# A change to a kernel

A Trainium2 kernel in raw Bass. Each change is traced through the code before it is run; then its result is given, and at the end why.

## The inputs

From the reference program:

~~~python
kernel_name = 'mk_flamingo_gated_d2_seqx_r8_3856e9'
~~~

The reference program's inputs, by name, type and shape:

~~~text
x: float32 [4, 256, 256]
ctx_512: float32 [4, 256, 64]
mask_SxS2_bk1: bool [256, 256]
mask_BxS2_bf0: bool [4, 256]
g_xattn: float32 [2]
g_ffn: float32 [2]
L0_xattn_Wq: float32 [64, 64]
L0_xattn_bq: float32 [64]
L0_xattn_Wk: float32 [64, 64]
L0_xattn_bk: float32 [64]
L0_ffn_router_w: float32 [8, 256]
L0_ffn_shared_gate: float32 [176, 256]
L0_ffn_shared_up: float32 [176, 256]
L0_ffn_shared_down: float32 [256, 176]
L0_ffn_w_gate: float32 [8, 176, 256]
L0_ffn_w_up: float32 [8, 176, 256]
L0_ffn_w_down: float32 [8, 256, 176]
L1_xattn_Wq: float32 [2048, 256]
L1_xattn_w_kc_q: float32 [16, 128, 192]
L1_xattn_w_kc_kv: float32 [16, 128, 64]
L1_xattn_W_qr: float32 [16, 192, 64]
L1_xattn_W_kr: float32 [16, 64, 64]
L1_xattn_Wo: float32 [256, 2048]
L1_ffn_Wr: float32 [256, 8]
L1_ffn_Wg: float32 [8, 256, 256]
L1_ffn_Wu: float32 [8, 256, 256]
L1_ffn_Wd: float32 [8, 256, 256]
~~~

## The kernel

This version passes the check below. Parts that the changes do not touch are left out, as marked.

~~~python
from contextlib import ExitStack
import numpy as np
import concourse.bass as bass
from concourse import mybir
ALU = mybir.AluOpType
ACT = mybir.ActivationFunctionType
F32 = mybir.dt.float32
F32R = mybir.dt.float32r
BF16 = mybir.dt.bfloat16
U8 = mybir.dt.uint8
U32 = mybir.dt.uint32
I32 = mybir.dt.int32
AX = mybir.AxisListType
P = 128
B, S, H = 4, 256, 256
T = S // P
HC = H // P
DC = 64
NE = 8
I0 = 176
J0 = NE * I0 // P
NH = 16
NP = NH // 2
KD, CQ, R = 128, 192, 64
# ... lines 25 to 32 left out
SORTED = NE + MORE
# ... lines 34 to 36 left out
def take(stage, n=1):
    while n != 0:
        if next(stage, "over") == "over":
            assert n is None
            return
        n = n and n - 1
def spread(a, n, b, m):
    for _, s in sorted([((i + 0.5) / n, 0) for i in range(n)] + [((i + 0.5) / m, 1) for i in range(m)]):
        take((a, b)[s])
def run_all(attn0, fold, keys, ffn0, attn1, ffn1_head, weights, plan, tiles):
    scores, fo, f, ks, a = attn0(), fold(), ffn0(0), keys(), None
    take(scores, 2)
    take(f)
    take(scores)
    take(f)
    take(fo)
    take(scores)
# ... lines 54 to 64 stand in the diff
    for b in range(B - 1):
        before, a = a, attn1(b)
        if before:
            take(before)
# ... lines 69 to 89 left out
        spread(a, NP + 1, f, 3)
        spread(a, 12, f, J0 + 1 - 3)
        spread(a, 2, f, NE + 2)
    before, a, heads, w, p, t = a, attn1(B - 1), [ffn1_head(b) for b in range(B)], weights(), plan(), tiles()
# ... lines 94 to 109 left out
    spread(a, 1 + NP + 1, w, 2)
# ... lines 111 to 118 left out
    for _ in range(3):
# ... lines 120 to 141 left out
def flamingo(nc, d, out):
    ctx = ExitStack()
    with ctx:
# ... lines 145 to 148 left out
        ident = sb("ident", [P, P])
# ... lines 150 to 157 left out
        bq0 = sb("bq0", [DC, 1])
        bk0 = sb("bk0", [DC, 1])
        SG = 2 * I0 + NE
        wr1 = sb("wr1", [P, HC, NE])
# ... lines 162 to 169 stand in the diff
        veps = sb("veps", [P, B, T])
        rstd = sb("rstd", [P, B, T])
        f = sb("f", [P, 2, T, H])
        fT = sb("fT", [P, 2, HC, S])
        fTb = sb("fTb", [P, HC, S], BF16)
# ... lines 175 to 180 left out
        at = sb("at", [P, T, 8], U32)
# ... lines 182 to 190 left out
        negm = sb("negm", [P, T, NH])
        negmT = sb("negmT", [NH // 2, S], F32R)
# ... lines 193 to 206 left out
        first = sb("first", [P, 2, NE])
# ... lines 208 to 222 left out
        owner = sb("owner", [1, MORE])
        w_at = sb("w_at", [1, 16], I32)
        fold_space = ExitStack()
        def folding(name, shape):
# ... lines 227 to 239 stand in the diff
        NXIN = 4
        Qm = sb("Qm", [P, 8, S], F32R)
        xin = Qm[:, 0:NXIN].bitcast(F32)
        xT = Qm[:, NXIN:8].rearrange("p (n a) s -> p n a s", n=2)
# ... lines 244 to 246 left out
        ctxn = passing("ctxn", [P, T, NH, DC])
        ctxs = passing("ctxs", [P, 2, NP, S], F32R)
        f2s = passing("f2s", [P, 2, HC * S], F32R)
        Qs = passing("Qs", [P, 2, NP, S], F32R)
        Mq = passing("Mq", [P, 2, HC, NH * DC], F32R)
        w_sgu = passing("w_sgu", [P, HC, SG])
        w_sd = passing("w_sd", [P, 2, H])
        NW, ND = HC * NE * I0, len(PIECES) * H
        late = passing("late", [P, 2 * NW + ND], BF16)
        wg0, wu0 = (late[:, n * NW:(n + 1) * NW].rearrange("p (c n) -> p c n", c=HC) for n in range(2))
# ... lines 257 to 266 left out
        gu_all = passing("gu_all", [P, J0 * 2 * S], BF16)
        gu = gu_all[:, :].rearrange("p (j a s) -> p j a s", j=J0, a=2)
# ... lines 269 to 275 left out
        egh = passing("egh", [P, 2 * J0 * S], BF16)
        egh32 = egh[:, :].bitcast(F32)
        eg, he = (egh[:, n * J0 * S:(n + 1) * J0 * S].rearrange("p (j s) -> p j s", j=J0) for n in range(2))
# ... lines 279 to 282 left out
        f3s = sb("f3s", [P, 2, HC * S], F32R)
# ... lines 284 to 291 left out
        def w1_gu(e, part, c):
            return (NE - 1 - e) * WE + (2 * part + c) * 512
        def w1_d(e, part, i):
            return (NE - 1 - e) * WE + 2048 + (2 * part + i) * H
        def w1_matrix(e, m, part):
            if m == 2:
                return W1[:, w1_d(e, part, 0):w1_d(e, part, 0) + IC * H].rearrange("p (c i) -> p c i", c=IC)
            at = w1_gu(e, part, 0)
            return W1[:, at:at + 1024].rearrange("p (c a i) -> p c a i", c=HC, a=2)[:, :, m]
        bank = [ctx.enter_context(nc.psum_tensor(f"bank{i}", [P, 512], F32)) for i in range(8)]
        def rows(bk):
            return bk[:].rearrange("p (t h) -> p t h", t=T)
# ... lines 304 to 310 stand in the diff
        ld_ga = [sem(f"ld_ga_{n}") for n in range(NGA)]
        ld_qm = [sem(f"ld_qm_{n}") for n in range(2)]
        zeroed = sem("zeroed")
# ... lines 314 to 317 left out
        S_ = {}
        for n in ("neg_half_set mask_f mask_sum var_eps rstd_ready "
                  "rope_step kT_ready k_hi k_split stats_done fx_ready f0_ready f2_ready f3_ready zero_set perm_set qk_sb qk_ready s0_ready "
# ... lines 321 to 327 stand in the diff
            S_[n] = sem(n)
        cnt = {}
        def done(ins, name, k=1):
            cnt[name] = cnt.get(name, 0) + k
            ins.then_inc(S_[name], k)
        def own(eng, name):
            eng.wait_ge(S_[name], cnt[name])
        def loaded(eng, *names):
            for n in names:
                eng.wait_ge(ld[n], n_ld[n])
        block = ctx.enter_context(nc.Block())
        def load(eng, dst, src, name):
            n_ld[name] += 16
            eng.dma_start(dst, src).then_inc(ld[name], 16)
        FILLS0 = J0 + NE
        def wait_fill0(pe, b, i):
            n = b * FILLS0 + i - 2
            if n >= 0:
                pb, k = divmod(n, FILLS0)
                if k < J0:
                    pe.wait_ge(S_["gu_sb"], pb * J0 + k + 1)
                else:
                    pe.wait_ge(S_["de_sb"], pb * NE + k - J0 + 1)
# ... lines 351 to 353 left out
        FILL_Q, FILL_S, FILL_ST, FILLS1 = 1, 5, 5 + NH, 5 + 2 * NH
        def bank1(b, i):
            return bank[5 + (b * FILLS1 + i) % 2]
        def wait_fill1(pe, b, i):
            n = b * FILLS1 + i - 2
            if n >= 0:
                pb, k = divmod(n, FILLS1)
# ... lines 361 to 363 left out
                elif k < FILL_S:
                    n = 4 * pb + k - FILL_Q + 1
                    pe.wait_ge(S_["q_split" if last else "q_full"], 2 * n if last else n)
                elif k < FILL_ST:
                    pe.wait_ge(S_["m_ready"], NH * pb + k - FILL_S + 1)
                else:
                    pe.wait_ge(S_["p_ready"], NH * pb + k - FILL_ST + 1)
# ... lines 371 to 373 left out
        def wait_full(eng, b, i):
            n = SPLITS * b + i - 2
            if n >= 0:
                pb, k = divmod(n, SPLITS)
# ... lines 378 to 384 left out
        def bank_v(b, pr):
            return bank[(7, 4)[pr % 2 if b < B - 1 else 0]]
# ... lines 387 to 393 left out
        def bank_s0(b):
            return bank[(2, 7)[b % 2]]
        def bank_k(n):
# ... lines 397 to 406 stand in the diff
            return bank[i % 2]
        def bank_g(i):
            return bank[2 + i % 2]
# ... lines 410 to 415 left out
        def w1_free(eng, e):
            if e < 5:
                eng.wait_ge(S_["w_used"], 8 * B)
            elif e == 5:
                eng.wait_ge(S_["q_ready"], 4 * B)
            else:
                eng.wait_ge(S_["sT_ready"], NH * B)
# ... lines 423 to 429 left out
        def _(sp):
            load(sp, cxT, d["cxT"], "attn0")
            load(sp, wq0[:], d["wq0T"], "attn0")
            load(sp, wk0[:], d["wk0T"], "attn0")
            load(sp, bq0[:], d["bq0"], "attn0")
            load(sp, bk0[:], d["bk0"], "attn0")
            xv = d["x"].rearrange("b (t p) h -> p b t h", p=P)
            for b in range(B):
                load(sp, x[:, b], xv[:, b], "x")
            load(sp, ident[:], d["ident"], "ident")
            load(sp, ids[:], d["ids"].to_broadcast([P, NE]), "ident")
            load(sp, w_sgu[:, :, 0:I0], d["sgT"].rearrange("(c p) n -> p c n", p=P), "shared")
            load(sp, w_sgu[:, :, I0:2 * I0], d["suT"].rearrange("(c p) n -> p c n", p=P), "shared")
# ... lines 443 to 456 stand in the diff
            load(sp, w_kv[:], d["kkv"], "kkv_wo")
# ... lines 458 to 464 stand in the diff
            load(sp, starts[:], d["starts"], "sort")
            load(sp, first[:], d["first"], "sort")
            sp.wait_ge(S_["zero_set"], 1)
            sp.dma_start(xs.rearrange("(n p) h -> p n h", p=P), zero[:, None, :].to_broadcast([P, SORTED, H])).then_inc(zeroed, 16)
            def load_w1(k):
                e, m = divmod(k, 3)
# ... lines 471 to 474 left out
            def queries_in(b, n):
                sp.wait_ge(S_["q_hi"], 8 * b + 2 * (n + 1))
                if n >= 2:
                    sp.wait_ge(S_["sT_ready"], NH * b + 4 * (n - 1))
                elif b:
                    sp.wait_ge(S_["sT_ready"], NH * b)
                for par in range(2):
                    at = 4 * (n % 2) + 2 * par
                    sp.dma_start(Qm[0:DC, at:at + 2].bitcast(F32),
                                 Qs[DC * par:DC * par + DC, par, 2 * n:2 * n + 2].bitcast(F32)).then_inc(ld_qm[n % 2], 16)
            def maxima_in(b, n):
                sp.wait_ge(S_["mT_sb"], 2 * b + n // 2 + 1)
                at = 4 * (n % 2)
                sp.dma_start(Qm[DC:DC + 1, at:at + 4].bitcast(F32), negmT[at:at + 4, None, :].bitcast(F32)).then_inc(ld_qm[n % 2], 16)
            def load_x(i):
                if i == 0:
                    sp.wait_ge(S_["perm_set"], 2)
                    sp.wait_ge(scattered, 16 * 2 * T * NS)
                    sp.wait_ge(S_["sT_ready"], NH * B)
# ... lines 494 to 544 left out
        def _(pool):
# ... lines 546 to 587 left out
            def gather():
                for par in range(2):
                    pool.wait_ge(y_out[par], 16 * ((SORTED + 1 - par) // 2))
# ... lines 591 to 638 left out
            for n, b in enumerate(LN_ORDER):
# ... lines 640 to 663 left out
                if n == B - 2:
                    pool.wait_ge(S_["s0_masked"], 2 * B)
                    load(pool, wd0, d["wd0T"].rearrange("n p h -> p n h"), "wd0")
            gather()
        @block.scalar
        def _(act):
            def attn0():
                loaded(act, "mask")
                done(act.activation(tgate[:], gates[:], ACT.Tanh), "act_const")
                loaded(act, "ident")
                done(act.activation(ident_b[:], ident[:], ACT.Copy), "act_const")
# ... lines 675 to 682 left out
                done(act.activation(Kl[DC:DC + 1, :], ident[DC:DC + 1, DC:DC + 1].to_broadcast([1, B * S]), ACT.Copy), "act_const")
                yield
            def ffn0(b):
# ... lines 686 to 690 left out
                done(act.activation(flat(fT[:, 0]), bank[0][:], ACT.Copy), "fT0_sb")
# ... lines 692 to 702 left out
                if b >= 1:
                    act.wait_ge(S_["w_used"], 8 * b)
                else:
                    act.wait_ge(S_["mask_sum"], B)
                done(act.activation(hsT[:, 0], bank[0][:, 0:S], ACT.Copy, scale=0.5), "hsT_sb")
                done(act.activation(hsT[0:I0 - P, 1], bank[0][0:I0 - P, S:2 * S], ACT.Copy, scale=0.5), "hsT_sb")
                yield
                if b == 0:
                    act.wait_ge(S_["s0_ready"], B)
                    act.wait_ge(S_["mask_f"], 2)
                    own(act, "act_const")
                if b >= 1:
                    act.wait_ge(S_["he_ready"], J0 * b)
                for j in range(J0):
                    act.wait_ge(S_["gu_ready"], b * J0 + j + 1)
                    done(act.activation(flat(gu[:, j]), bank0(b, j)[:], ACT.Copy), "gu_sb")
# ... lines 719 to 721 left out
                    done(act.activation(eg[:, j], eg[:, j], ACT.Copy, bias=1.0), "eg_ready")
                    yield
                yield
                for n in range(8):
                    m = 8 * b + n
                    act.wait_ge(S_["d_ready"], m + 1)
                    if m >= 2:
                        act.wait_ge(S_["cde_ready"], 2 * (m - 1))
                    done(act.activation(flat(de[:, m % 2]), bank0(b, J0 + n)[:], ACT.Copy), "de_sb")
# ... lines 731 to 734 left out
            def keys():
                yield
                for n in range(2):
                    act.wait_ge(S_["kT_ready"], n + 1)
                    for lo in (0, DC):
# ... lines 740 to 765 stand in the diff
                    done(act.activation(flat(Go[:, 0, 2 * n:2 * n + 2]), bank_go(n)[:], ACT.Copy), "g_hi")
                    yield
            def attn1(b):
                yield
# ... lines 770 to 772 left out
                done(act.activation(f2s[:, 0], bank1(b, 0)[:], ACT.Copy), "f2_hi")
                yield
                def copy_max(g):
# ... lines 776 to 779 left out
                    done(act.activation(negmT[:], bank[7][0:NP, g * S:(g + 1) * S], ACT.Copy), "mT_sb")
                for n in range(4):
                    act.wait_ge(S_["q_ready"], 4 * b + n + 1)
                    if b >= 1 and n == 0:
                        act.wait_ge(S_["sT_ready"], NH * b)
                    for par in range(2):
                        half = slice(DC * par, DC * par + DC)
                        done(act.activation(flat(Qs[half, par, 2 * n:2 * n + 2]), bank1(b, FILL_Q + n)[half, :], ACT.Copy), "q_hi")
                    if b < B - 1:
                        done(act.activation(wait_full(act, b, n), bank1(b, FILL_Q + n)[:], ACT.Copy), "q_full")
                    yield
                for k in range(NP):
                    if k == NP // 2:
                        copy_max(0)
# ... lines 794 to 800 stand in the diff
                        act.wait_ge(S_["sT_ready"], n + 1)
                        if n >= 3:
                            act.wait_ge(S_["pv_ready"], n - 2)
# ... lines 804 to 806 left out
                    if h >= 7 and (h - 7) % 4 == 0:
# ... lines 808 to 811 left out
                        done(act.activation(flat(ctxs[:, 0, 2 * k:2 * k + 2]), bank_c(b)[:], ACT.Copy), "cT_hi")
                        if b < B - 1:
                            done(act.activation(wait_full(act, b, 4 + k), bank_c(b)[:], ACT.Copy), "cT_full")
                    if h < NH + 3:
# ... lines 816 to 818 left out
            def ffn1_head(b):
# ... lines 820 to 823 left out
                else:
                    act.wait_ge(S_["w_used"], 8 * B)
                done(act.activation(flat(fT[:, 0]), bank_head(b)[:], ACT.Copy), "fT3_sb")
                if b == NS:
                    done(act.activation(f3s[:, 0], bank_head(b)[:], ACT.Copy), "f3_hi")
# ... lines 829 to 832 left out
            def weights():
                for e in range(NE):
                    w1_free(act, e)
                    for m in range(3):
                        k = 3 * e + m
                        w1_loaded(act, k)
                        done(act.activation(w1_matrix(e, m, 0), w_in[:, k % NWIN].rearrange("p (c i) -> p c i", c=IC), ACT.Copy), "w1_hi")
# ... lines 840 to 842 left out
            def tiles():
                def lead_x(i):
# ... lines 845 to 847 left out
                    done(act.activation(xT[:, i % 2, 0], bank_x(i)[:, 0:HC * P], ACT.Copy), "xT_hi")
# ... lines 849 to 851 left out
                for s in range(TILES + 3):
# ... lines 853 to 859 left out
                    if 2 <= s < SORTED + 2:
# ... lines 861 to 864 left out
                        done(act.activation(y[:, i % 2], bank_d(i)[:, 0:H], ACT.Copy), "y_sb")
                    if s + 2 < SORTED:
                        lead_x(s + 2)
                    if 1 <= s < TILES + 1:
# ... lines 869 to 872 left out
                        done(act.activation(hTs[:, i % 2, 0], bank_h(i), ACT.Copy), "hT1_hi")
# ... lines 874 to 877 left out
        def _(pe):
# ... lines 879 to 904 left out
            def ffn0(b):
                yield
                pe.wait_ge(S_["f0_ready"], 2 * (b + 1))
                if b == 0:
                    loaded(pe, "ident")
# ... lines 910 to 916 left out
                if b == 0:
                    loaded(pe, "shared")
                else:
                    pe.wait_ge(S_["y_sum"], b)
                    if b >= 2:
                        ctx_left(pe, 4 * (b - 1))
                for t in range(T):
                    for c in range(HC):
# ... lines 925 to 930 left out
                for t in range(T):
                    pe.transpose(bank[0][:, t * P:(t + 1) * P], hs[:, t, 0:P], ident[:])
                for t in range(T):
                    ins = pe.transpose(bank[0][0:I0 - P, S + t * P:S + (t + 1) * P], hs[:, t, P:I0], ident[:])
# ... lines 935 to 937 left out
                loaded(pe, "wg0", "wu0")
                for j in range(J0):
# ... lines 940 to 944 left out
                    for a, w in enumerate((wg0, wu0)):
                        for c in range(HC):
# ... lines 947 to 950 left out
                def weigh(n):
# ... lines 952 to 956 left out
                    pe.wait_ge(S_["cde_ready"], 2 * (m + 1))
                    for a in range(2):
                        ins = pe.matmul(o, ident_b[:], cde[:, m % 2, a], start=False, stop=(q == 3 and a == 1))
                    done(ins, "w_used")
                yield
                loaded(pe, "wd0")
                pe.wait_ge(S_["act_const"], 3)
                pe.wait_ge(S_["hsT_sb"], 2 * (b + 1))
                pe.wait_ge(S_["he_ready"], J0 * (b + 1))
                for n in range(8):
                    t, q = n // 4, n % 4
                    bk = wait_fill0(pe, b, J0 + n)
                    for a in range(2):
                        ps = [(i, j) for i, (e, j, _, _) in enumerate(PIECES) if e == 2 * q + a]
# ... lines 971 to 973 left out
                    done(ins, "d_ready")
# ... lines 975 to 978 left out
                    weigh(n)
                    yield
                yield
# ... lines 982 to 1046 stand in the diff
                        pe.wait_ge(S_["g_lo"], 1)
                    for j in range(2):
                        for par in range(2):
                            h = 2 * (2 * n + j) + par
                            ins = pe.matmul(bank_go(n)[par * DC:(par + 1) * DC, j * H:(j + 1) * H], w_kv[:, h], w_o[:, h],
                                            start=True, stop=True)
                    done(ins, "g_fold")
                    yield
            def output(b, t, pr):
                if (t, pr) == (0, 0):
                    pe.wait_ge(S_["cT_lo"], 4 * (b + 1))
                    pe.wait_ge(S_["ctx_ready"], NP * (b + 1))
                for k, (pc, pg) in enumerate(PARTS):
                    ins = pe.matmul(bank[4][:, t * H:(t + 1) * H], ctxs[:, pc, pr, t * P:(t + 1) * P], Go[:, pg, pr],
                                    start=(pr == 0 and k == 0), stop=(pr == NP - 1 and k == 2))
                if (t, pr) == (T - 1, NP - 1):
                    done(ins, "o_ready")
            def attn1(b):
                kb = slice(b * S, (b + 1) * S)
# ... lines 1066 to 1072 stand in the diff
                pe.wait_ge(S_["f2_lo"], b + 1)
                for n in range(4):
                    bk = wait_fill1(pe, b, FILL_Q + n)
                    for j in range(2):
                        pr = 2 * n + j
                        steps = [(c, pm, pf) for c in range(HC) for pm, pf in PARTS]
                        for k, (c, pm, pf) in enumerate(steps):
                            ins = pe.matmul(bk[:, j * S:(j + 1) * S], Mq[:, pm, c, pr * P:(pr + 1) * P],
# ... lines 1081 to 1083 left out
                def turn_max(g):
                    pe.wait_ge(S_["m_ready"], NH * b + NP * (g + 1))
                    if b and g == 0:
                        pe.wait_ge(S_["ctx_ready"], NP * b)
                    for t in range(T):
                        ins = pe.transpose(bank[7][0:NP, g * S + t * P:g * S + (t + 1) * P], negm[:, t, g * NP:(g + 1) * NP], ident[:])
                    done(ins, "mT_ready")
                for h in range(NH):
                    par, pr = h % 2, h // 2
                    bk = wait_fill1(pe, b, FILL_S + h)
                    pe.wait_ge(S_["q_split"], 8 * b + 2 * (pr // 2 + 1))
                    for t in range(T):
                        ins = pe.matmul(bk[:, t * S:(t + 1) * S], Qs[:, par, pr, t * P:(t + 1) * P], Kh[:, kb],
# ... lines 1097 to 1105 left out
                def scores_T(h):
                    par, pr = h % 2, h // 2
# ... lines 1108 to 1110 left out
                    for t in range(T):
                        o = bk[:, t * S:(t + 1) * S]
                        kt = slice(b * S + t * P, b * S + (t + 1) * P)
                        pe.matmul(o, Kh[:, kt], Qs[:, par, pr], start=True, stop=False)
                        ins = pe.matmul(o, Kl[0:DC + 1, kt], Qm[0:DC + 1, qm_at(h)], start=False, stop=True)
                    done(ins, "sT_ready")
                def values(h):
                    n = NH * b + h
# ... lines 1119 to 1124 left out
                    if h == 2:
                        if b == B - 1:
                            pe.wait_ge(S_["ctx_ready"], m)
                        elif b:
                            pe.wait_ge(S_["x3_ready"], b)
                    for t in range(T):
                        for lt in range(T):
                            at, frm = (h % 2 * T + t) * P, (b * T + lt) * (DC + 1)
                            ins = pe.matmul(bank_v(b, h // 2)[:, at:at + P], pT[:, n % 3, lt, t * P:(t + 1) * P], kv_all[:, frm:frm + P],
                                            start=(lt == 0), stop=(lt == 1))
                    done(ins, "pv_ready")
                def turn_ctx(k):
# ... lines 1137 to 1141 left out
                    elif b == B - 1:
# ... lines 1143 to 1145 left out
                    for j in range(2):
                        for t in range(T):
                            pr = 2 * k + j
# ... lines 1149 to 1208 left out
            def tiles():
                more = []
                def turn_x(i):
# ... lines 1212 to 1214 left out
                    elif i == 1:
                        pe.wait_ge(S_["de_sb"], NE * B)
# ... lines 1217 to 1221 left out
                def read_table():
                    pe.wait_ge(S_["table_ready"], 1)
                    _, vs = nc.values_load_multi_w_load_instructions(
# ... lines 1225 to 1232 left out
                def x_of(i, px, c):
                    if i < SORTED:
                        return xT[:, i % 2, px, c * P:(c + 1) * P]
                    at = c * S + (i - SORTED) % T * P
                    return f3s[:, px, at:at + P]
                def gate_up(i):
# ... lines 1239 to 1243 left out
                    if i == 0:
                        pe.wait_ge(S_["de_sb"], NE * B)
                    elif i == 1:
                        pe.wait_ge(S_["y_sum"], B)
# ... lines 1248 to 1290 left out
        def _(dve):
# ... lines 1292 to 1311 left out
            def attn0():
# ... lines 1313 to 1332 left out
                def add(b):
                    k = b % 2
                    dve.wait_ge(S_["exp0"], 2 * (b + 1))
                    dve.wait_ge(S_["act_const"], 1)
# ... lines 1337 to 1396 left out
            def choose(lgs, b):
# ... lines 1398 to 1409 left out
                done(dve.tensor_copy(at_f[:], at[:, :, 0:2]), "router_step")
# ... lines 1411 to 1423 left out
            def ffn0(b):
                if b:
                    dve.wait_ge(S_["fT0_ready"], b)
                    own(dve, "y_sum")
# ... lines 1428 to 1430 left out
                if b:
                    dve.wait_ge(S_["gu_ready"], J0 * b)
# ... lines 1433 to 1446 left out
                for j in range(J0):
                    dve.wait_ge(S_["eg_ready"], J0 * b + j + 1)
                    with nc.allow_low_precision(reason="the reference rounds each step of this sigmoid to bfloat16"):
                        done(dve.reciprocal(eg[:, j], eg[:, j]), "e1")
                    if b and j == 0:
                        dve.wait_ge(S_["d_ready"], NE * b)
# ... lines 1453 to 1455 left out
                    if j < J0 - 1:
                        yield
                own(dve, "e1")
                weigh_up(J0 - 1)
                yield
                for n in range(8):
# ... lines 1462 to 1464 left out
                    dve.wait_ge(S_["de_sb"], m + 1)
                    if m >= 2:
                        dve.wait_ge(S_["w_used"], m - 1)
                    for a in range(2):
                        done(dve.tensor_scalar(cde[:, m % 2, a], de[:, m % 2, a], comb[:, t, 2 * q + a:2 * q + a + 1], None, ALU.mult),
                             "cde_ready")
                yield
                yield
                dve.wait_ge(S_["w_used"], 8 * (b + 1))
                done(dve.tensor_tensor(f[:, 0], rows(bank[3]), f[:, 0], ALU.add), "y_sum")
                own(dve, "y_sum")
# ... lines 1476 to 1479 left out
            def keys():
                yield
                for n in range(2):
                    dve.wait_ge(S_["k_hi"], 2 * n + 2)
                    done(dve.tensor_tensor(Kl[0:DC, n * 512:(n + 1) * 512], bank_k(n)[0:DC, :],
# ... lines 1485 to 1494 stand in the diff
                    done(dve.tensor_tensor(flat(Go[:, 1, 2 * n:2 * n + 2]), bank_go(n)[:], flat(Go[:, 0, 2 * n:2 * n + 2]).bitcast(F32),
                                           ALU.subtract), "g_lo")
                    yield
# ... lines 1498 to 1502 left out
            def attn1(b):
# ... lines 1504 to 1508 left out
                done(dve.tensor_tensor(f2s[:, 1], bank1(b, 0)[:], f2s[:, 0].bitcast(F32), ALU.subtract), "f2_lo")
                yield
                for n in range(4):
# ... lines 1512 to 1514 left out
                    for par in range(2 if b == B - 1 else 0):
                        hi = slice(DC * par, DC * par + DC)
                        lo = slice(DC * (1 - par), DC * (1 - par) + DC)
                        done(dve.tensor_tensor(flat(Qs[lo, par, 2 * n:2 * n + 2]), pb[hi, :],
                                               flat(Qs[hi, par, 2 * n:2 * n + 2]).bitcast(F32), ALU.subtract), "q_split")
# ... lines 1520 to 1522 left out
                for h in range(NH):
                    dve.wait_ge(S_["s_ready"], NH * b + h + 1)
# ... lines 1525 to 1530 left out
                def split_ctx(k):
# ... lines 1532 to 1534 left out
                    done(dve.tensor_tensor(flat(ctxs[:, 1, 2 * k:2 * k + 2]), bank_c(b)[:],
                                           flat(ctxs[:, 0, 2 * k:2 * k + 2]).bitcast(F32), ALU.subtract), "cT_lo")
                for h in range(NH + 4):
                    if h >= 3 and h % 2 and h <= NH + 1:
                        pr = (h - 3) // 2
                        m = NP * b + pr
                        dve.wait_ge(S_["pv_ready"], 2 * (m + 1))
                        if b and pr == 0:
                            dve.wait_ge(S_["cT_ready"], 4 * b)
                        if b == 0 and pr == 0:
                            dve.wait_ge(S_["g_fold"], 4)
                        o = bank_v(b, pr)[:].rearrange("p (a t c) -> p a t c", a=2, t=T)
                        done(dve.reciprocal(rden[:, m % 2], o[:, :, :, DC]), "pv_step")
                        own(dve, "pv_step")
                        done(dve.tensor_tensor(ctxn[:, :, 2 * pr:2 * pr + 2].rearrange("p t a d -> p a t d"), o[:, :, :, 0:DC],
# ... lines 1550 to 1552 left out
                    if h == NH + 3:
                        split_ctx(3)
                    if h < NH + 3:
# ... lines 1556 to 1559 left out
            def ffn1_head(b):
# ... lines 1561 to 1563 left out
                elif b == NS:
                    own(dve, "y_sum")
                normalise(b, f3_of(b), "f3_ready")
                yield
                if b == NS:
                    dve.wait_ge(S_["f3_hi"], 1)
                    done(dve.tensor_tensor(f3s[:, 1], bank_head(b)[:], f3s[:, 0].bitcast(F32), ALU.subtract), "f3_lo")
# ... lines 1571 to 1617 left out
            def tiles():
# ... lines 1619 to 1623 left out
                def add(n):
                    bt, k = divmod(n, 2)
                    b, t = divmod(bt, T)
# ... lines 1627 to 1630 left out
                def add_dense(n):
                    e, t = divmod(n, T)
# ... lines 1633 to 1643 left out
                for s in range(TILES + 3):
# ... lines 1645 to 1657 left out
                    if 1 <= s < TILES + 1:
# ... lines 1659 to 1662 left out
                        done(dve.tensor_tensor(hTs[:, i % 2, 1], bank_h(i), hTs[:, i % 2, 0].bitcast(F32), ALU.subtract), "hT1_lo")
# ... lines 1664 to 1681 left out
def down_pieces(w_down):
    rows = w_down.transpose(0, 2, 1).reshape(J0, P, H)
    out = np.zeros((len(PIECES), P, H), w_down.dtype)
    for n, (_, j, lo, hi) in enumerate(PIECES):
        out[n, lo:hi] = rows[j, lo:hi]
    return out
def kernel(**inputs):
# ... lines 1689 to 1692 left out
    arrays = {
        "x": i["x"], "ctx_512": i["ctx_512"], "cxT": i["ctx_512"].reshape(B * S, DC).T,
        "mask_s": i["mask_SxS2_bk1"], "mask_k": i["mask_BxS2_bf0"].reshape(1, B * S),
        "g": np.stack([i["g_xattn"], i["g_ffn"]]),
        "wq0T": i["L0_xattn_Wq"].T, "wk0T": i["L0_xattn_Wk"].T,
        "bq0": i["L0_xattn_bq"].reshape(DC, 1), "bk0": i["L0_xattn_bk"].reshape(DC, 1),
        "sgT": i["L0_ffn_shared_gate"].T, "suT": i["L0_ffn_shared_up"].T, "rwT": i["L0_ffn_router_w"].T,
# ... lines 1700 to 1706 stand in the diff
        "kkv": i["L1_xattn_w_kc_kv"].transpose(1, 0, 2), "woT": i["L1_xattn_Wo"].T,
        "L1_ffn_Wr": i["L1_ffn_Wr"], "L1_ffn_Wg": i["L1_ffn_Wg"], "L1_ffn_Wu": i["L1_ffn_Wu"], "L1_ffn_Wd": i["L1_ffn_Wd"],
        "ident": np.eye(P, dtype=np.float32), "ids": np.arange(NE, dtype=np.float32)[None], "cos": cos, "sin": sin,
        "tri": np.broadcast_to(P * np.tril(np.ones((NE, NE), np.float32), -1), (P, NE, NE)),
        "steps": np.broadcast_to(P * np.arange(1, 2 * NS, dtype=np.float32), (P, 2 * NS - 1)),
        "starts": np.broadcast_to(P * np.arange(MORE, dtype=np.float32), (P, MORE)),
        "first": np.broadcast_to(P * np.stack([np.arange(NE, dtype=np.float32), NE - 1 - np.arange(NE, dtype=np.float32)]), (P, 2, NE)),
# ... lines 1714 to 1722 left out
~~~

## The check

Each version is built for the chip and then run in the instruction-level simulator with its race detector on. The run must end, and the outputs must be finite and agree with the reference within bounds. A version can fail by a data race, a semaphore race, a deadlock, NaN or inf, wrong values, a read of memory that it has not written, or a refusal by the build. The simulator fills memory that was never written with NaN and refuses most reads of bytes that still belong to an earlier tile.

## Change 1, to the kernel above

~~~diff
--- before.py
+++ after.py
@@ -54,11 +54,10 @@
     take(f)
     take(scores)
     take(f)
-    take(fo)
+    take(fo, 3)
     take(f)
     take(fo)
-    spread(f, J0 + 1, fo, 6)
-    take(fo, 2)
+    spread(f, J0 + 1, fo, 5)
     take(ks, None)
     spread(f, NE + 2, fo, 4)
     take(fo, None)
@@ -162,8 +161,7 @@
         Go = sb("Go", [P, 2, NP, H], F32R)
         probs = sb("probs", [P, 3 * T * S])
         pT = probs[:, :].rearrange("p (n t s) -> p n t s", n=3, t=T)
-        ea_s = [probs[:, n * 512:(n + 1) * 512] for n in range(2)]
-        eb_s = [probs[:, 1024 + n * H:1024 + (n + 1) * H] for n in range(2)]
+        As = [probs[:, n * 512:(n + 1) * 512] for n in range(2)]
         x = sb("x", [P, B, T, H])
         stats = sb("stats", [P, T, 6])
         mv = sb("mv", [P, B, T, 2])
@@ -227,13 +225,13 @@
             return fold_space.enter_context(nc.sbuf_tensor(name, shape, F32))
         w_q = folding("w_q", [P, NH, H])
         w_o = folding("w_o", [P, NH, H])
-        w_kq = folding("w_kq", [P, NH, CQ])
+        w_kqa = folding("w_kqa", [P, NH, KD])
+        w_kqb = folding("w_kqb", [P, NP, KD])
         w_qra = folding("w_qra", [P, NH, R])
         w_qrb = folding("w_qrb", [P, NP, R])
         w_kr = folding("w_kr", [P, NP, DC])
         w_kv = folding("w_kv", [P, NH, DC])
-        f_s = folding("f_s", [P, 2, H])
-        mt_s = folding("mt_s", [P, 2, H])
+        Bs = [folding(f"Bs{n}", [P, 512]) for n in range(2)]
         fold_space.close()
         NWIN = 4
         w_in = sb("w_in", [P, NWIN, IC * H])
@@ -304,7 +302,7 @@
         def flat(ap):
             return ap.rearrange("p a b -> p (a b)")
         ld = {n: sem("ld_" + n) for n in ("ident", "x", "cx", "attn0", "mask", "shared", "wg0", "wu0", "wd0",
-                                          "qr_kr", "kq_0", "kq_1", "wq_0", "wq_1", "kkv_wo", "ffn1", "sort")}
+                                          "qr", "kr", "kq_0", "kq_1", "wq_0", "wq_1", "kkv_wo", "ffn1", "sort")}
         n_ld = {n: 0 for n in ld}
         ld_w1 = [sem(f"ld_w1_{n}") for n in range(NWIN)]
         ld_xin = [sem(f"ld_xin_{n}") for n in range(NXIN)]
@@ -321,7 +319,7 @@
                   "s0_masked max0 exp0 attn0_step x1_ready x2_ready x3_ready half_set w1_hi w1_lo "
                   "fT0_ready fT2_ready fT3_ready fT0_sb f2_hi f2_lo q_full cT_full fT3_sb fTb_ready su_ready gu_ready gu_sb eg_exp eg_ready e1 he_ready "
                   "router_step router_sb router_exp th_ready hs_ready hsT_ready hsT_sb "
-                  "d_ready de_sb cde_ready w_used y_sum e_fold ea_sb eb_sb f_fold f_sb mt_fold mt_sb m_fold m_hi m_lo g_fold g_hi g_lo act_const "
+                  "d_ready de_sb cde_ready w_used y_sum a_fold a_sb b_fold b_sb m_fold m_hi m_lo g_fold g_hi g_lo act_const "
                   "q_ready q_hi q_split s_ready m_ready mT_ready mT_sb sT_ready p_ready pv_ready ctx_ready pv_step "
                   "cT_ready cT_hi cT_lo o_ready r1_ready chosen_ready rank_ready plan_step slots_ready table_ready wk_ready "
                   "xT_ready xT_hi xT_lo f3_hi f3_lo comb_ready gu1_ready t1_ready v1_ready h1_ready hT1_ready hT1_hi hT1_lo d1_ready y_sb acc_ready sum_ready").split():
@@ -397,10 +395,12 @@
             return bank[4 + n]
         def bank_go(n):
             return bank[(6, 7, 5)[n % 3]]
-        def fold_out():
-            return bank[7][:, 0:H].rearrange("p (c k) -> p c k", c=HC)
-        def m_of(part, pr):
-            return Mq[:, part, :, pr * P:(pr + 1) * P]
+        def bank_m(n):
+            return bank[(4, 7)[n % 2]]
+        def bank_b(par):
+            return bank[5 + par]
+        def m_of(part, n):
+            return Mq[:, part, n % 2, n // 2 * 512:(n // 2 + 1) * 512]
         def bank_c(b):
             return bank[0 if b < B - 1 else 4]
         def bank_x(i):
@@ -443,14 +443,14 @@
             load(sp, w_sgu[:, :, 2 * I0:SG], d["rwT"].rearrange("(c p) n -> p c n", p=P), "shared")
             load(sp, w_sd[:, 0, :], d["sdT"][0:P, :], "shared")
             load(sp, w_sd[0:I0 - P, 1, :], d["sdT"][P:I0, :], "shared")
+            load(sp, w_qra[:], d["qra"], "qr")
+            load(sp, w_qrb[:], d["qrb"], "qr")
             for g in range(2):
-                hs8 = slice(8 * g, 8 * g + 8)
-                load(sp, w_kq[:, hs8], d["kq"][:, hs8], f"kq_{g}")
-                load(sp, w_q[:, hs8], d["wq"][:, hs8], f"wq_{g}")
-                if g == 0:
-                    load(sp, w_qra[:], d["qra"], "qr_kr")
-                    load(sp, w_qrb[:], d["qrb"], "qr_kr")
-                    load(sp, w_kr[:], d["kr"], "qr_kr")
+                load(sp, w_kqa[:, 8 * g:8 * g + 8], d["kqa"][:, 8 * g:8 * g + 8], f"kq_{g}")
+                load(sp, w_kqb[:, 4 * g:4 * g + 4], d["kqb"][:, 4 * g:4 * g + 4], f"kq_{g}")
+            load(sp, w_kr[:], d["kr"], "kr")
+            for g in range(2):
+                load(sp, w_q[:, 8 * g:8 * g + 8], d["wq"][:, 8 * g:8 * g + 8], f"wq_{g}")
             load(sp, cx, d["ctx_512"].rearrange("b (t p) c -> p (b t) c", p=P), "cx")
             load(sp, cos, d["cos"].rearrange("(t p) c -> p t c", p=P), "cx")
             load(sp, sin, d["sin"].rearrange("(t p) c -> p t c", p=P), "cx")
@@ -458,7 +458,7 @@
             load(sp, w_o[:], d["woT"].rearrange("(h k) c -> k h c", k=KD), "kkv_wo")
             load(sp, wr1[:], d["L1_ffn_Wr"].rearrange("(c p) e -> p c e", p=P), "ffn1")
             sp.wait_ge(S_["g_fold"], 4)
-            sp.wait_ge(S_["m_fold"], NP)
+            sp.wait_ge(S_["m_fold"], 4)
             load(sp, perm_in[:], d["perm_c"], "sort")
             load(sp, tri[:], d["tri"], "sort")
             load(sp, steps[:], d["steps"], "sort")
@@ -740,26 +740,19 @@
                         done(act.activation(Kh[lo:lo + DC, n * 512:(n + 1) * 512], bank_k(n)[0:DC, :], ACT.Copy), "k_hi")
                     yield
             def fold():
-                for s in range(NP + 3):
-                    if s < NP:
-                        act.wait_ge(S_["e_fold"], s + 1)
-                        if s >= 2:
-                            act.wait_ge(S_["f_fold"], s - 1)
-                        done(act.activation(ea_s[s % 2], bank[4][:], ACT.Copy), "ea_sb")
-                        done(act.activation(eb_s[s % 2], bank[5][:, 0:H], ACT.Copy), "eb_sb")
-                    if s >= 3:
-                        act.wait_ge(S_["m_fold"], s - 2)
-                        done(act.activation(m_of(0, s - 3), fold_out(), ACT.Copy), "m_hi")
-                    if 1 <= s < NP + 1:
-                        act.wait_ge(S_["f_fold"], s)
-                        if s >= 3:
-                            act.wait_ge(S_["mt_fold"], s - 2)
-                        done(act.activation(f_s[:, (s - 1) % 2], bank[6][:, 0:H], ACT.Copy), "f_sb")
-                    if 2 <= s < NP + 2:
-                        act.wait_ge(S_["mt_fold"], s - 1)
-                        if s >= 4:
-                            act.wait_ge(S_["m_fold"], s - 3)
-                        done(act.activation(mt_s[:, (s - 2) % 2], bank[7][:, 0:H], ACT.Copy), "mt_sb")
+                for g in range(2):
+                    yield
+                    act.wait_ge(S_["a_fold"], g + 1)
+                    done(act.activation(As[g], bank[4][:], ACT.Copy), "a_sb")
+                    yield
+                for g in range(2):
+                    act.wait_ge(S_["b_fold"], g + 1)
+                    for par in range(2):
+                        done(act.activation(Bs[par][:, g * H:(g + 1) * H], bank_b(par)[:, g * H:(g + 1) * H], ACT.Copy), "b_sb")
+                    yield
+                for n in range(4):
+                    act.wait_ge(S_["m_fold"], n + 1)
+                    done(act.activation(m_of(0, n), bank_m(n)[:], ACT.Copy), "m_hi")
                     yield
                 for n in range(4):
                     act.wait_ge(S_["g_fold"], n + 1)
@@ -794,7 +787,7 @@
                     yield
                 yield
                 if b == 0:
-                    act.wait_ge(S_["f_fold"], NP)
+                    act.wait_ge(S_["b_fold"], 2)
                 for h in range(NH + 4):
                     if h < NH:
                         n = NH * b + h
@@ -982,65 +975,68 @@
             def keys():
                 yield
                 pe.wait_ge(S_["rope_step"], 6)
-                pe.wait_ge(S_["eb_sb"], NP)
+                pe.wait_ge(S_["m_lo"], 3)
                 for n in range(2):
                     for k in range(4):
                         ins = pe.transpose(bank_k(n)[0:DC, k * P:(k + 1) * P], kv[:, 4 * n + k, 0:DC], ident[:])
                     done(ins, "kT_ready")
                     yield
             def fold():
-                def both(first):
-                    return ((first + par, slice(DC * par, DC * par + DC)) for par in range(2))
-                def of_q(p):
-                    if p % 4 == 0:
-                        loaded(pe, f"kq_{p // 4}", f"wq_{p // 4}")
-                    if p:
-                        pe.wait_ge(S_["eb_sb"], p)
-                    for h, half in both(2 * p):
-                        pe.matmul(bank[4][:, (h % 2) * H:(h % 2 + 1) * H], w_kq[:, h, 0:P], w_q[:, h], start=True, stop=True)
-                    for h, half in both(2 * p):
-                        ins = pe.matmul(bank[5][half, 0:H], w_kq[:, h, P:CQ], w_q[:, h], start=True, stop=True)
-                    done(ins, "e_fold")
-                def of_r(p):
-                    if p == 0:
-                        loaded(pe, "qr_kr")
-                    pe.wait_ge(S_["eb_sb"], p + 1)
-                    if p:
-                        pe.wait_ge(S_["f_sb"], p)
-                    for h, half in both(2 * p):
-                        pe.matmul(bank[6][half, 0:H], w_qra[:, h], ea_s[p % 2][:, (h % 2) * H:(h % 2 + 1) * H], start=True, stop=False)
-                        ins = pe.matmul(bank[6][half, 0:H], w_qrb[half, p], eb_s[p % 2][half], start=False, stop=True)
-                    done(ins, "f_fold")
-                def of_d(p):
-                    pe.wait_ge(S_["f_sb"], p + 1)
-                    if p == 0:
+                def half(h):
+                    return slice(DC * (h % 2), DC * (h % 2) + DC)
+                def of_r(q):
+                    g = q // 2
+                    if q == 0:
+                        loaded(pe, "qr")
+                    if q % 2 == 0:
+                        loaded(pe, f"kq_{g}")
+                        if g:
+                            pe.wait_ge(S_["a_sb"], g)
+                    for h in range(4 * q, 4 * q + 4):
+                        o = bank[4][half(h), h // 2 % 4 * KD:(h // 2 % 4 + 1) * KD]
+                        pe.matmul(o, w_qra[:, h], w_kqa[:, h], start=True, stop=False)
+                        ins = pe.matmul(o, w_qrb[half(h), h // 2], w_kqb[half(h), h // 2], start=False, stop=True)
+                    if q % 2:
+                        done(ins, "a_fold")
+                def of_d(g):
+                    if g == 0:
+                        loaded(pe, "kr")
+                    else:
+                        pe.wait_ge(S_["b_sb"], 2 * g)
+                    pe.wait_ge(S_["a_sb"], g + 1)
+                    for h in range(8 * g, 8 * g + 8):
+                        ins = pe.matmul(bank_b(h % 2)[:, h // 2 * DC:(h // 2 + 1) * DC], As[g][half(h), h // 2 % 4 * KD:(h // 2 % 4 + 1) * KD],
+                                        w_kr[half(h), h // 2], start=True, stop=True)
+                    done(ins, "b_fold")
+                def of_q(n):
+                    g, c = divmod(n, 2)
+                    if c == 0:
+                        loaded(pe, f"wq_{g}")
+                        pe.wait_ge(S_["b_sb"], 2 * (g + 1))
+                    if n == 1:
                         pe.wait_ge(S_["s0_masked"], 2 * B - 1)
-                    else:
-                        pe.wait_ge(S_["m_lo"], p)
-                    for h, half in both(2 * p):
-                        ins = pe.matmul(bank[7][half, 0:H], w_kr[half, p], f_s[half, p % 2], start=True, stop=True)
-                    done(ins, "mt_fold")
-                def turn(p):
-                    pe.wait_ge(S_["mt_sb"], p + 1)
-                    for c in range(HC):
-                        ins = pe.transpose(bank[7][:, c * P:(c + 1) * P], mt_s[:, p % 2, c * P:(c + 1) * P], ident[:])
+                    elif n >= 2:
+                        pe.wait_ge(S_["m_lo"], n - 1)
+                    for h in range(8 * g, 8 * g + 8):
+                        at, frm, wide = h % 8 * DC, h // 2 * DC, DC if h % 8 > 5 else 2 * DC
+                        ins = pe.matmul(bank_m(n)[:, at:at + wide], w_q[:, h, c * P:(c + 1) * P], Bs[h % 2][:, frm:frm + wide],
+                                        start=True, stop=True)
                     done(ins, "m_fold")
-                for s in range(NP + 3):
-                    if s < NP:
-                        of_q(s)
-                    if s >= 3:
-                        turn(s - 3)
-                    if 1 <= s < NP + 1:
-                        of_r(s - 1)
-                    if 2 <= s < NP + 2:
-                        of_d(s - 2)
+                for q in range(4):
+                    of_r(q)
+                    yield
+                for g in range(2):
+                    of_d(g)
+                    yield
+                for n in range(4):
+                    of_q(n)
                     yield
                 loaded(pe, "kkv_wo")
                 for n in range(4):
                     if n == 0:
-                        pe.wait_ge(S_["f_sb"], NP)
+                        pe.wait_ge(S_["b_sb"], 4)
                     elif n == 1:
-                        pe.wait_ge(S_["m_lo"], NP)
+                        pe.wait_ge(S_["m_lo"], 4)
                     elif n == 2:
                         pe.wait_ge(S_["k_split"], 2)
                     elif n == 3:
@@ -1066,7 +1062,7 @@
                 yield
                 pe.wait_ge(S_["f2_ready"], 2 * (b + 1))
                 if b == 0:
-                    pe.wait_ge(S_["m_lo"], NP)
+                    pe.wait_ge(S_["m_lo"], 4)
                     pe.wait_ge(S_["g_lo"], 4)
                 transpose_f(wait_fill1(pe, b, 0), f[:, 1], "fT2_ready")
                 yield
@@ -1485,10 +1481,11 @@
                                            Kh[0:DC, n * 512:(n + 1) * 512].bitcast(F32), ALU.subtract), "k_split")
                     yield
             def fold():
-                for s in range(NP + 3):
-                    if s >= 3:
-                        dve.wait_ge(S_["m_hi"], s - 2)
-                        done(dve.tensor_tensor(m_of(1, s - 3), fold_out(), m_of(0, s - 3).bitcast(F32), ALU.subtract), "m_lo")
+                for _ in range(6):
+                    yield
+                for n in range(4):
+                    dve.wait_ge(S_["m_hi"], n + 1)
+                    done(dve.tensor_tensor(m_of(1, n), bank_m(n)[:], m_of(0, n).bitcast(F32), ALU.subtract), "m_lo")
                     yield
                 for n in range(4):
                     dve.wait_ge(S_["g_hi"], n + 1)
@@ -1700,7 +1697,8 @@
         "sdT": i["L0_ffn_shared_down"].T,
         "wg0T": i["L0_ffn_w_gate"].reshape(NE * I0, H).T, "wu0T": i["L0_ffn_w_up"].reshape(NE * I0, H).T,
         "wd0T": down_pieces(i["L0_ffn_w_down"]),
-        "wq": i["L1_xattn_Wq"].reshape(NH, KD, H).transpose(1, 0, 2), "kq": i["L1_xattn_w_kc_q"].transpose(1, 0, 2),
+        "wq": i["L1_xattn_Wq"].reshape(NH, KD, H).transpose(1, 0, 2), "kqa": i["L1_xattn_w_kc_q"][:, :, 0:P].transpose(2, 0, 1),
+        "kqb": i["L1_xattn_w_kc_q"][:, :, P:CQ].reshape(NP, 2, KD, R).transpose(1, 3, 0, 2).reshape(P, NP, KD),
         "qra": i["L1_xattn_W_qr"][:, 0:P].transpose(1, 0, 2),
         "qrb": i["L1_xattn_W_qr"][:, P:CQ].reshape(NP, 2, R, R).transpose(1, 2, 0, 3).reshape(P, NP, R),
         "kr": i["L1_xattn_W_kr"].reshape(NP, 2, DC, R).transpose(1, 3, 0, 2).reshape(P, NP, DC),
~~~

### Trace

1. Hunks in order.
 - `run_all`: takes of `fo` regrouped.
 - `ea_s`/`eb_s` become `As`, two 512-column views of `probs`.
 - Folding space: `w_kq`, `f_s`, `mt_s` become `w_kqa`, `w_kqb`, `Bs`.
 - Load semaphore `qr_kr` split into `qr` and `kr`.
 - Seven fold semaphores replaced by `a_fold a_sb b_fold b_sb`.
 - `bank_m` (banks 4, 7), `bank_b` (5, 6), new `m_of`.
 - SP loads reordered; `m_fold` wait is 4.
 - ACT fold rewritten; `pT` guard is `b_fold` 2.
 - PE `keys`, `fold`, and the g waits rewritten; `attn1` waits `m_lo` 4.
 - DVE fold rewritten.
 - Host arrays `kqa`, `kqb`.

2. Algebra. Old: E = kqᵀ·wq, F = qrᵀ·E, mt = krᵀ·F in pairs, then transposed. New `of_r`: lhsT `w_qra[:, h]` [128,64], rhs `w_kqa[:, h]` [128,128], plus the 64-row remainder, giving A = qrᵀ·kqᵀ [64,128]. `of_d`: lhsT A [64,128], rhs kr [64,64], giving B = Aᵀ·kr [128,64]. `of_q`: lhsT `w_q[:, h, c*P:(c+1)*P]` [128,128], rhs B, giving wqᵀ·B [128 of H, 64]. The product is the transpose of old mt, so the PE transpose is not needed. Only fp32 association changes.

3. Host layouts. `kqa` takes `[NH,KD,0:128]` to `[128,NH,KD]`, matching the tile. `kqb` takes [NH,KD,64] to [NP,2,KD,64] to [2,64,NP,KD] to [128,NP,KD]; head h sits in half h%2, slot h//2, which is what `w_kqb[half(h), h // 2]` reads. `w_qrb` and `w_kr` use the same half. Both operands of each 64-row matmul start at one partition.

4. Destination layout. Old pair pr wrote `Mq[:, part, :, pr*128:+128]`, so head h has columns 64h. New n=3 gives c=1, g=1, columns 512:1024, head 8 at 0 and head 15 at 448 within them. Same places.

5. Are the overlapping outputs of `of_q` harmful? `wide` is 128 for h%8 up to 5, else 64. h=0 writes 0:128, h=1 writes 64:192, up to h=5 writing 320:448, h=6 writing 384:448, h=7 writing 448:512. Every extra half is overwritten by the next head with `start=True`. The Trainium skill's PSUM page says that PSUM writes land in issue order, and no group stays open, so cleared bits cost nothing. Reads of `Bs`: h=5 reads 128:256, h=6 and 7 read 192:256; g=1 ends at 512. None reaches a column beyond the half that `b_sb` 2(g+1) covers.

6. Bank 4 in `of_r`. Each head opens and closes its two-matmul group before the next `start`, so clearing bits loses no partial sum. q=0,1 fill pairs 0..3 and `a_fold` is 1. q=2 waits `a_sb` 1 before reuse. q=3 gives `a_fold` 2. Good.

7. Row tiles. In `of_d` even heads use rows 0-63 and odd heads rows 64-127. The skill's PSUM page warns that different row tiles may not write one bank and quadrant together. `bank_b(h % 2)` sends them to bank 5 and bank 6. In `of_r` the remainder matmuls of the two halves write different partitions. No conflict.

8. Banks 5 and 6. `of_d(0)` fills columns 0:256; ACT copies both (`b_sb` 2); `of_d(1)` waits `b_sb` 2 and `a_sb` 2, then fills 256:512. ACT's second copy fills `Bs` 256:512 while `of_q(0)` and `of_q(1)` read only 0:256. `of_q(2)` waits `b_sb` 4. Ordered.

9. Banks 4 and 7 in `of_q`. n=0 on bank 4 follows `of_d(1)`, which waited `a_sb` 2, so bank 4 was evacuated. n=2 waits `m_lo` 1, n=3 waits `m_lo` 2. DVE waits `m_hi` n+1 before its read, so ACT and DVE do not read one bank together, and `m_lo` implies that both are done.

10. n=1 writes all 512 columns of bank 7, where `mt` wrote only 256, behind the unchanged `s0_masked` count 2*B-1. Could the eighth increment still be a read of bank 7? The mask lines are left out. Old mt already wrote that bank on all 128 partitions behind the same count, and the bank and quadrant, whatever the columns, are the collision unit. The new write is also at fold take 8 instead of 3, after ffn0 steps. This stays a small doubt, without a printed line that shows a fault.

11. Stage alignment. Takes of `fo` before `ks`: 1+3+1+5 = 10. PE has 4 of `of_r`, 2 of `of_d`, 4 of `of_q` = 10. ACT yields at 1, copies A at 2, yields at 3, copies A at 4, B at 5 and 6, M at 7 to 10. DVE idles for 6 and splits at 7 to 10. `a_fold` 1 comes in PE take 2, `a_fold` 2 in take 4. Each consumer is at or after its producer and each PE wait is met in an earlier or equal take, so no cycle appears. Four g takes follow in all three.

12. `keys` waits `m_lo` 3: n=2, the last user of bank 4, is evacuated; bank 5 is covered because `of_q(2)` followed `b_sb` 4. DVE produces `m_lo` 3 before its own keys. For g: n=0 (bank 6) has `b_sb` 4; n=1 (bank 7) has `m_lo` 4; n=2 (bank 5) has `k_split` 2; n=3 keeps its `g_lo` wait. All are reachable totals: `m_lo` 4, `b_sb` 4, `m_fold` 4.

13. Space per partition: removed 12288+2048+2048 = 16384; added 8192+4096+2*2048 = 16384. Footprint is unchanged. Later tiles on these bytes: SP waits `m_fold` 4 and `g_fold` 4 before its late loads; ACT's `f2s` and `Qs` writes follow PE work issued after `m_lo` 4 and `g_lo` 4. `Bs` and `w_q` have their last readers in `m_fold` 4.

14. `As` occupies `probs` 0:1024, inside the old extent. Its last readers signal `b_fold` 2, which ACT awaits before `pT` at b=0.

15. Loads: `kq_g` now counts two DMAs, 32, and `loaded` waits on the full total. `kr` is awaited in `of_d(0)`, `wq_g` at c=0. No printed use of a removed name remains.

16. Weighing: all dataflow, counts and bank handovers close. The riskiest new access is the full-width write of bank 7 in `of_q(1)`, held by `pe.wait_ge(S_["s0_masked"], 2 * B - 1)`; what its final increment covers is left out. The forecast is that the version passes.

Verdict before the run: it passes the check (chance of passing: 80 in 100).

### Result

The version passed the check. It also gave the right result on a Trainium2 chip.

## Why change 1 passed

A near version failed with a data race:

~~~text
PsumBankConflict: PSUM bank conflict (core 0): PE WRITE(bank5) and the earlier PE WRITE(bank5) both use PSUM bank 5, partitions 0-31, and nothing orders them: the earlier instruction is PE instruction #61 and engine PE is only synchronized with PE instructions through #40. PSUM collision: two Tensor Engine matmuls from different row tiles (stationary operands at SBUF partitions 0 and 64, tiling mode 64x128) write the same PSUM bank quadrant (partitions 0-127 and 0-127) without ordering. The PE array runs different row tiles of one tiling mode concurrently; on trn2 this is NRT error 1004 (PSUM_COLLISION) at 4 or more fp32 columns per matmul and silently wrong sums at 1-2 columns.
[cut]
~~~

From that version to this one (the hunks that bear on the fault; 5 others are left out):

~~~diff
--- before.py
+++ after.py
@@ -397,5 +397,7 @@
             return bank[(6, 7, 5)[n % 3]]
         def bank_m(n):
-            return bank[6 + n % 2]
+            return bank[(4, 7)[n % 2]]
+        def bank_b(par):
+            return bank[5 + par]
         def m_of(part, n):
             return Mq[:, part, n % 2, n // 2 * 512:(n // 2 + 1) * 512]
@@ -1000,8 +1003,8 @@
                         loaded(pe, "kr")
                     else:
-                        pe.wait_ge(S_["b_sb"], g)
+                        pe.wait_ge(S_["b_sb"], 2 * g)
                     pe.wait_ge(S_["a_sb"], g + 1)
                     for h in range(8 * g, 8 * g + 8):
-                        ins = pe.matmul(bank[5][:, h % 8 * DC:(h % 8 + 1) * DC], As[g][half(h), h // 2 % 4 * KD:(h // 2 % 4 + 1) * KD],
+                        ins = pe.matmul(bank_b(h % 2)[:, h // 2 * DC:(h // 2 + 1) * DC], As[g][half(h), h // 2 % 4 * KD:(h // 2 % 4 + 1) * KD],
                                         w_kr[half(h), h // 2], start=True, stop=True)
                     done(ins, "b_fold")
~~~

The place most easily broken is `of_d`, where each matmul contracts over 64 rows. Even heads take `As[g][half(h), ...]` and `w_kr[half(h), h // 2]` from partitions 0-63, odd heads from 64-127. Every product has 128 output rows, so it covers all four quadrants of its bank. The line that keeps this right is the destination `bank_b(h % 2)[:, h // 2 * DC:(h // 2 + 1) * DC]` with `return bank[5 + par]`: bank 5 sees only row tile 0 and bank 6 only row tile 64.

The near version wrote `bank[5][:, h % 8 * DC:(h % 8 + 1) * DC]` for both parities. Its message names two PE writes to bank 5, stationary operands at partitions 0 and 64, mode 64x128, unordered. The pair is likely two neighbouring heads of one `of_d` call; the message gives only #61. Disjoint columns did not help.

The rule is in both the message and the Trainium skill's PSUM page: TensorE writes from different row tiles of one tiling mode into one bank and quadrant collide, and software must order or separate them.

The remainder matmuls of `of_r` also alternate row tiles in one bank, but `bank[4][half(h), ...]` puts them on different partitions. `of_q` uses all 128 rows, so its overlapping outputs land in issue order.

The trace in hindsight. The forecast was right. Step 7 decided it: it named the row-tile rule, the two row halves and the split over banks 5 and 6, which is exactly what the near version lacked. Step 10 rested on left-out mask lines; the run shows no conflict on bank 7 behind `pe.wait_ge(S_["s0_masked"], 2 * B - 1)` in the simulated program, so the doubt is settled for this program, though what the eighth increment covers stays unprinted. The passing result agrees with the bank handovers of steps 8, 9 and 12.

To carry over. When a change has 64-row matmuls that alternate between partitions 0 and 64, check for each unordered pair of one tiling mode that the outputs differ in PSUM bank or in quadrant; disjoint columns of one bank are not enough.
